# A change to a kernel

A Trainium2 kernel in raw Bass. Each change is traced through the code before it is run; then its result is given, and at the end why.

## The inputs

From the reference program:

~~~python
kernel_name = 'mk_prb_d1_jaxref_r8_0e0523'
~~~

The reference program's inputs, by name, type and shape:

~~~text
L0_attn_x: float32 [32, 256, 128]
L0_attn_Wq: float32 [128, 128]
L0_attn_bq: float32 [128]
L0_attn_Wk: float32 [128, 128]
L0_attn_bk: float32 [128]
L0_attn_Wv: float32 [128, 128]
L0_attn_bv: float32 [128]
L0_attn_Wl: float32 [128, 128]
L0_attn_bl: float32 [128]
L0_attn_Wo: float32 [128, 128]
L0_attn_bo: float32 [128]
L0_ffn_gate_w: float32 [128, 8]
L0_ffn_gate_b: float32 [8]
L0_ffn_w1: float32 [8, 128, 512]
L0_ffn_b1: float32 [8, 512]
L0_ffn_w2: float32 [8, 512, 128]
L0_ffn_b2: float32 [8, 128]
L0_ffn_ln_g: float32 [128]
L0_ffn_ln_b: float32 [128]
~~~

## The kernel

This version passes the check below.

~~~python
from contextlib import ExitStack
import numpy as np
import concourse.bass as bass
from concourse import mybir
from concourse.alu_op_type import AluOpType as ALU
F32 = mybir.dt.float32
F32R = mybir.dt.float32r
ACT = mybir.ActivationFunctionType
AX = mybir.AxisListType
P = 128
D = 128
SEQ = 256
BLK = 512
T = BLK // P
H = 16
HD = D // H
PL = H // 4
E = 8
FF = 512
FC = FF // P
NCH = E * FC
EPS = 1e-5
TEMP = 0.9
SCALE = 1.0 / float(np.sqrt(HD))
RING = 10
HRING = 4
LAG = 8
GATE_LAG = 2
DVE_CHUNKS = (0, 2, 4, 6)
PSLOTS = 2
UNITS = H
MAX0 = 10
GT_AT = 2
NORM_AT = 6
WO_AT = 10
STORE_AT = 18
MT_AT = 28
STAGE = 6
DOWN_AT = (-1, -1, -1, 0, 1, 2, 3, 4)
ACCT_AT = 6
XT_AT = 8
Q_AT = 11
K_AT = 11
GEXP_AT = 13
UP0_AT = 13
def build(nc, x, wq, bq, wk, bk, wv, bv, wl, wlp, bl, blp, wo, bo, gate_w, gate_b, w1, b1t, w2, b2t,
          ln_g, ln_b, out):
    NB = x.shape[0] * x.shape[1] // BLK
    x_blk = x.rearrange("(b s) (p u) d -> b p s (u d)", s=2, u=2)
    out_blk = out.rearrange("(b s) (p u) d -> b p s (u d)", s=2, u=2)
    with ExitStack() as ctx:
        def sb(name, shape, dt=F32):
            return ctx.enter_context(nc.sbuf_tensor(name, shape, dt))
        def ps(name, shape):
            return ctx.enter_context(nc.psum_tensor(name, shape, F32))
        def sem(name):
            return ctx.enter_context(nc.semaphore(name))
        q_dram = nc.dram_tensor("q_dram", [4, 32, PL, BLK], F32).ap()
        k_dram = nc.dram_tensor("k_dram", [4, 32, PL, BLK], F32).ap()
        m_dram = nc.dram_tensor("m_dram", [4, PL, BLK], F32).ap()
        g_dram = nc.dram_tensor("g_dram", [E, BLK], F32).ap()
        o_dram = nc.dram_tensor("o_dram", [4, 32, PL, BLK], F32).ap()
        w1_hi, w1_lo = sb("w1_hi", [P, NCH, P], F32R), sb("w1_lo", [P, NCH, P], F32R)
        w2_hi, w2_lo = sb("w2_hi", [P, NCH, P], F32R), sb("w2_lo", [P, NCH, P], F32R)
        wq_hi, wq_lo = sb("wq_hi", [P, D], F32R), sb("wq_lo", [P, D], F32R)
        wk_hi, wk_lo = sb("wk_hi", [P, D], F32R), sb("wk_lo", [P, D], F32R)
        wv_hi, wv_lo = sb("wv_hi", [P, D], F32R), sb("wv_lo", [P, D], F32R)
        gw_hi, gw_lo = sb("gw_hi", [P, E], F32R), sb("gw_lo", [P, E], F32R)
        wo_sb = sb("wo_sb", [P, D])
        cols = sb("cols", [P, 4])
        bv_col = sb("bv_col", [P, 1])
        b1_sb = sb("b1_sb", [P, NCH])
        b2_sb = sb("b2_sb", [P, E])
        gb_bc = sb("gb_bc", [P, E])
        v_bias = sb("v_bias", [P, D])
        res_bias = sb("res_bias", [P, D])
        lng_bc = sb("lng_bc", [P, D])
        ident = sb("ident", [P, P])
        gw_raw = sb("gw_raw", [P, E])
        before = sb("before", [P, E, E])
        pause = sb("pause", [P, 1])
        half = sb("half", [P, T])
        x_sb = sb("x_sb", [P, T, D])
        stats, mv, vare, rstd = sb("stats", [P, T, 6]), sb("mv", [P, T, 2]), sb("vare", [P, T]), sb("rstd", [P, T])
        xn = sb("xn", [P, T, D])
        xT = sb("xT", [P, 2, BLK], F32R)
        Qs, Ks = sb("Qs", [P, PL, BLK], F32R), sb("Ks", [P, PL, BLK], F32R)
        V1 = sb("V1", [P, T, H, 2 * HD])
        mx = sb("mx", [P, T, H])
        mT = sb("mT", [H, BLK], F32R)
        prob = sb("prob", [P, PSLOTS, 2, BLK])
        o_sb = sb("o_sb", [P, PL, BLK])
        num, den = sb("num", [P, BLK]), sb("den", [P, BLK])
        xres, base = sb("xres", [P, T, D]), sb("base", [P, T, D])
        z0 = sb("z0", [P, T, E])
        z, gexp, gate = sb("z", [P, T, E]), sb("gexp", [P, T, E]), sb("gate", [P, T, E])
        keep, gmax, gsum = sb("keep", [P, T, E]), sb("gmax", [P, T]), sb("gsum", [P, T])
        cmp_a, cmp_b = sb("cmp_a", [P, T, E, E]), sb("cmp_b", [P, T, E, E])
        gT = sb("gT", [E, BLK])
        G = sb("G", [P, E, BLK])
        h = sb("h", [P, HRING, BLK])
        h_hi, h_lo = sb("h_hi", [P, RING, BLK], F32R), sb("h_lo", [P, RING, BLK], F32R)
        q_hl, k_hl = h_hi[:, STAGE:STAGE + 2, :], h_hi[:, STAGE + 2:STAGE + 4, :]
        y_g, accT = sb("y_g", [P, BLK]), sb("accT", [P, BLK])
        stats2, mv2, vare2, rstd2 = sb("stats2", [P, T, 6]), sb("mv2", [P, T, 2]), sb("vare2", [P, T]), sb("rstd2", [P, T])
        fin = sb("fin", [P, T, D])
        up_ps = ps("up_ps", [P, 2, BLK])
        y_ps = ps("y_ps", [P, 2, BLK])
        s_ps = ps("s_ps", [P, 2, 2, BLK])
        a_ps, b_ps = y_ps[:, 0, :], y_ps[:, 1, :]
        mT_ps = s_ps[0:H, 0, 0, :]
        w_in = sem("w_in")
        stage_in = [sem("stage_in0"), sem("stage_in1")]
        w_ready = [sem(f"w_ready{n}") for n in range(4)]
        small_ready = sem("small_ready")
        const_ready = sem("const_ready")
        dve_const = sem("dve_const")
        setup_pe = sem("setup_pe")
        x_in = sem("x_in")
        ln1_step = sem("ln1_step")
        rstd_ready = sem("rstd_ready")
        xn_ready = sem("xn_ready")
        xres_ready = sem("xres_ready")
        xT_ps_ready = sem("xT_ps_ready")
        xT_step = sem("xT_step")
        qkvg_ps = sem("qkvg_ps")
        strips_set = sem("strips_set")
        strips_stored = sem("strips_stored")
        qk_split = sem("qk_split")
        v_ready = sem("v_ready")
        z_step = sem("z_step")
        keep_step = sem("keep_step")
        qk_stored = sem("qk_stored")
        qk_loaded = [sem("qk_loaded0"), sem("qk_loaded1")]
        scores_ready = sem("scores_ready")
        max_done = sem("max_done")
        mT_ps_ready = sem("mT_ps_ready")
        mT_ready = sem("mT_ready")
        m_stored = sem("m_stored")
        m_loaded = sem("m_loaded")
        exp_done = sem("exp_done")
        av_done = sem("av_done")
        o_out = sem("o_out")
        o_stored = sem("o_stored")
        o_loaded = sem("o_loaded")
        norm_step = sem("norm_step")
        wo_ps_ready = sem("wo_ps_ready")
        base_ready = sem("base_ready")
        gexp_ready = sem("gexp_ready")
        gate_step = sem("gate_step")
        gT_ps_ready = sem("gT_ps_ready")
        gT_ready = sem("gT_ready")
        g_stored = sem("g_stored")
        g_loaded = sem("g_loaded")
        up_done = sem("up_done")
        gelu_done = sem("gelu_done")
        lo_done = sem("lo_done")
        split_step = sem("split_step")
        down_done = sem("down_done")
        acc_step = sem("acc_step")
        accT_ps_ready = sem("accT_ps_ready")
        ln2_step = sem("ln2_step")
        rstd2_ready = sem("rstd2_ready")
        fin_step = sem("fin_step")
        out_done = sem("out_done")
        W_SMALL = 16 * 18
        LN1, LN2, ZST, KEEP, GST, NORM = 3, 4, 3, 6, 4, 2
        ACC = 2 * E
        def unit(n):
            return n // 4, n % 2 * 2, n // 2 % 2
        def gelus(b, n):
            return b * (2 * NCH - len(DVE_CHUNKS)) + 2 * (n + 1) - sum(m <= n for m in DVE_CHUNKS)
        def lows(b, n):
            return b * (NCH - len(DVE_CHUNKS)) + n + 1 - sum(m <= n for m in DVE_CHUNKS)
        def split_of(b, n):
            if n in DVE_CHUNKS:
                return split_step, b * 2 * len(DVE_CHUNKS) + 2 * DVE_CHUNKS.index(n) + 2
            return lo_done, lows(b, n)
        def split_w(engine, n):
            stage = G[:, 4 * (n % 2):4 * (n % 2) + 4, :].rearrange("p a (b c) -> p (a b) c", c=P)
            hi, lo = ((w1_hi, w1_lo), (w2_hi, w2_lo))[n // 2]
            at = slice(16 * (n % 2), 16 * (n % 2) + 16)
            engine.wait_ge(stage_in[n % 2], 16 * (n // 2) + 16)
            engine.tensor_copy(hi[:, at, :], stage).then_inc(w_ready[n], 1)
            engine.wait_ge(w_ready[n], 1)
            engine.tensor_tensor(lo[:, at, :], stage, hi[:, at, :].bitcast(F32), ALU.subtract).then_inc(w_ready[n], 1)
        def has_max_unit(n):
            return MAX0 <= n < MAX0 + UNITS
        w1_v = w1.rearrange("e d f -> d e f")
        w2_v = w2.rearrange("e (c p) d -> p (e c) d", p=P)
        halves = [w1_v[:, 0:4, :], w1_v[:, 4:8, :], w2_v[:, 0:16, :], w2_v[:, 16:32, :]]
        block = ctx.enter_context(nc.Block())
        @block.sync
        def _(sp):
            sp.dma_start(x_sb[:, :, :].rearrange("p (s u) d -> p s (u d)", s=2), x_blk[0]).then_inc(x_in, 16)
            for dst, src in ((cols[:, 0:1], bq), (cols[:, 1:2], bk), (cols[:, 2:3], blp), (bv_col[:, :], bv),
                             (xn[:, 0, :], wq), (xn[:, 1, :], wk), (xn[:, 2, :], wv), (xn[:, 3, :], wl),
                             (xres[:, 0, :], wlp)):
                sp.dma_start(dst, src).then_inc(w_in, 16)
            for n in range(2):
                sp.dma_start(G[:, 4 * n:4 * n + 4, :], halves[n]).then_inc(stage_in[n], 16)
            def store_qk():
                for dram, t, src in ((q_dram, q_hl, (0, 0, 1)), (k_dram, k_hl, (0, 1, 0))):
                    for c in range(3):
                        sp.dma_start(dram[:, 8 * c:8 * c + 8, :, :].rearrange("j r g n -> (r g) j n"),
                                     t[:, src[c], :].bitcast(F32)).then_inc(qk_stored, 16)
            def load_qk(side):
                planes = slice(side * PL // 2, (side + 1) * PL // 2)
                for strips, dram in ((Qs, q_dram), (Ks, k_dram)):
                    sp.dma_start(strips[:, planes, :].bitcast(F32),
                                 dram[:, :, planes, :].rearrange("j r g n -> (j r) g n")).then_inc(qk_loaded[side], 16)
            def load_g():
                sp.dma_start(G[:, :, :], g_dram.partition_broadcast(P)).then_inc(g_loaded, 16)
            def store_o(planes):
                sp.dma_start(o_dram[:, :, planes, :].rearrange("j r g n -> (j r) g n"), o_sb[:, planes, :]).then_inc(o_stored, 16)
            def block_moves(b, x_next, last=False):
                s = (lambda v: v) if isinstance(b, int) else sp.snap
                w_1, w_16, w_split, w_qks = s(b + 1), s(b * 16 + 16), s(b * 4 + 8), s(b * 96 + 192)
                w_ohalf, w_olast, w_o2 = s(b * 4 + 2), s(b * 4 + 4), s(b * 32 + 32)
                w_acc, w_scores = s(b * ACC + ACC), s(b * 2 * UNITS + 2 * UNITS)
                w_gT, w_g = s(b + 2), s(b * 16 + 32)
                sp.wait_ge(xres_ready, w_1)
                sp.dma_start(x_sb[:, :, :].rearrange("p (s u) d -> p s (u d)", s=2), x_next).then_inc(x_in, 16)
                sp.wait_ge(mT_ready, w_1)
                sp.dma_start(m_dram.rearrange("j g n -> (j g) n"), mT[:, :].bitcast(F32)).then_inc(m_stored, 16)
                sp.wait_ge(m_stored, w_16)
                sp.dma_start(Qs[24:P:32, :, :].bitcast(F32), m_dram).then_inc(m_loaded, 16)
                sp.wait_ge(o_out, w_ohalf)
                store_o(slice(0, PL // 2))
                if not last:
                    sp.wait_ge(qk_split, w_split)
                    store_qk()
                sp.wait_ge(o_out, w_olast)
                store_o(slice(PL // 2, PL))
                sp.wait_ge(o_stored, w_o2)
                sp.dma_start(num[:, :], o_dram[:, 0:8, :, :].rearrange("j r g n -> (r g) j n")).then_inc(o_loaded, 16)
                sp.dma_start(den[:, :], o_dram[:, 8:16, :, :].rearrange("j r g n -> (r g) j n")).then_inc(o_loaded, 16)
                if not last:
                    sp.wait_ge(qk_stored, w_qks)
                    sp.wait_ge(scores_ready, w_scores)
                    load_qk(0)
                    sp.wait_ge(gT_ready, w_gT)
                    sp.dma_start(g_dram, gT[:, :]).then_inc(g_stored, 16)
                    sp.wait_ge(g_stored, w_g)
                    sp.wait_ge(acc_step, w_acc)
                    load_g()
                    load_qk(1)
            sp.wait_ge(qk_split, 4)
            store_qk()
            sp.wait_ge(gT_ready, 1)
            sp.dma_start(g_dram, gT[:, :]).then_inc(g_stored, 16)
            sp.wait_ge(qk_stored, 96)
            sp.wait_ge(strips_stored, 128)
            load_qk(0)
            load_qk(1)
            sp.wait_ge(g_stored, 16)
            for n in range(4):
                sp.wait_ge(w_ready[n], 2)
            load_g()
            block_moves(0, x_blk[1])
            with sp.Fori(0, NB - 2) as i:
                block_moves(i + 1, x_blk[2:NB][i])
            block_moves(NB - 1, x_blk[NB - 1], last=True)
        @block.gpsimd
        def _(pool):
            nc.gpsimd.memset(ident[:, :], 0.0)
            nc.gpsimd.memset(before[:, :, :], 1.0)
            nc.gpsimd.memset(half[:, :], -0.5).then_inc(const_ready, 1)
            pool.wait_ge(const_ready, 1)
            nc.gpsimd.affine_select(out=ident[:, :], in_=ident[:, :], compare_op=ALU.not_equal, fill=1.0,
                                    base=0, pattern=[[-1, P]], channel_multiplier=1).then_inc(const_ready, 1)
            nc.gpsimd.affine_select(out=before[:, :, :], in_=before[:, :, :], compare_op=ALU.is_gt, fill=0.0,
                                    base=0, pattern=[[1, E], [-1, E]], channel_multiplier=0).then_inc(const_ready, 1)
            pool.wait_ge(const_ready, 3)
            def rstd_of(b):
                pool.wait_ge(ln1_step, b * LN1 + 3)
                nc.gpsimd.tensor_tensor(rstd[:, :], vare[:, :], half[:, :], ALU.pow).then_inc(rstd_ready, 1)
            def residual(b, first):
                if not first:
                    pool.wait_ge(base_ready, b)
                pool.wait_ge(x_in, b * 16 + 16)
                nc.gpsimd.tensor_tensor(xres[:, :, :], x_sb[:, :, :], res_bias[:, :].unsqueeze(1).broadcast_to((P, T, D)),
                                        ALU.add).then_inc(xres_ready, 1)
            def low_part(b, n):
                pool.wait_ge(gelu_done, gelus(b, n))
                if n >= RING:
                    pool.wait_ge(down_done, b * NCH + n - RING + 1)
                nc.gpsimd.tensor_tensor(h_lo[:, n % RING, :], h[:, n % HRING, :], h_hi[:, n % RING, :].bitcast(F32),
                                        ALU.subtract).then_inc(lo_done, 1)
            def rstd2_of(b):
                pool.wait_ge(ln2_step, b * LN2 + 3)
                nc.gpsimd.tensor_tensor(rstd2[:, :], vare2[:, :], half[:, :], ALU.pow).then_inc(rstd2_ready, 1)
            def scale(b):
                pool.wait_ge(ln2_step, b * LN2 + 4)
                nc.gpsimd.tensor_tensor(fin[:, :, :], fin[:, :, :], lng_bc[:, :].unsqueeze(1).broadcast_to((P, T, D)),
                                        ALU.mult).then_inc(fin_step, 1)
            def add_base(b):
                pool.wait_ge(base_ready, b + 1)
                pool.wait_ge(fin_step, b * 2 + 1)
                nc.gpsimd.tensor_tensor(fin[:, :, :], fin[:, :, :], base[:, :, :], ALU.add).then_inc(fin_step, 1)
            def turn(b, first):
                for n in range(NCH):
                    if n not in DVE_CHUNKS:
                        low_part(b, n)
                    if n == WO_AT + 1:
                        if not first:
                            add_base(b - 1)
                        residual(b, first)
                rstd_of(b + 1)
                rstd2_of(b)
                scale(b)
            rstd_of(0)
            for n in (1, 3):
                split_w(nc.gpsimd, n)
            pool.wait_ge(small_ready, 1)
            turn(0, True)
            with pool.Fori(1, NB) as i:
                turn(i, False)
            add_base(NB - 1)
        @block.scalar
        def _(act):
            for dst, src in ((wo_sb[:, :], wo), (gw_raw[:, :], gate_w), (b1_sb[:, :], b1t),
                             (b2_sb[:, :], b2t), (gb_bc[:, :], gate_b.partition_broadcast(P)),
                             (xres[:, 1, :], bl.partition_broadcast(P)), (res_bias[:, :], bo.partition_broadcast(P)),
                             (xres[:, 2, :], ln_b.partition_broadcast(P)), (lng_bc[:, :], ln_g.partition_broadcast(P))):
                act.dma_start(dst, src).then_inc(w_in, 16)
            act.wait_ge(strips_set, 1)
            for dram in (q_dram, k_dram):
                for j in range(4):
                    act.dma_start(dram[j, 24:32], Ks[0:8, :, :].bitcast(F32)).then_inc(strips_stored, 16)
            act.wait_ge(small_ready, 1)
            def gate_exp(b):
                act.wait_ge(z_step, b * ZST + 2)
                nc.scalar.activation(gexp[:, :, :], z0[:, :, :], ACT.Exp, scale=1.0 / TEMP).then_inc(gexp_ready, 1)
            def softmax_exp(b, n):
                act.wait_ge(scores_ready, b * 2 * UNITS + UNITS + n + 1)
                if n >= PSLOTS:
                    act.wait_ge(av_done, b * UNITS + n - PSLOTS + 1)
                nc.scalar.activation(prob[:, n % PSLOTS], s_ps[:, n % 2], ACT.Exp, scale=SCALE).then_inc(exp_done, 1)
            def gelu(b, n, stage_free):
                act.wait_ge(up_done, b * NCH + n + 1)
                if n >= HRING:
                    act.wait_ge(*split_of(b, n - HRING))
                nc.scalar.activation(h[:, n % HRING, :], up_ps[:, n % 2, :], ACT.Gelu, bias=b1_sb[:, n:n + 1]).then_inc(gelu_done, 1)
                if n in DVE_CHUNKS:
                    return
                if n == STAGE + 1:
                    act.wait_ge(*stage_free)
                if n >= RING:
                    act.wait_ge(down_done, b * NCH + n - RING + 1)
                nc.scalar.activation(h_hi[:, n % RING, :], up_ps[:, n % 2, :], ACT.Gelu, bias=b1_sb[:, n:n + 1]).then_inc(gelu_done, 1)
            def store_out(b):
                act.wait_ge(fin_step, b * 2 + 2)
                act.dma_start(out_blk[b], fin[:, :, :].rearrange("p (s u) d -> p s (u d)", s=2)).then_inc(out_done, 16)
            def turn(b, first):
                for n in range(NCH):
                    gelu(b, n, (qk_stored, b * 96 + 96))
                    if n == STORE_AT and not first:
                        store_out(b - 1)
                for n in range(UNITS):
                    softmax_exp(b, n)
                    if n == GEXP_AT:
                        gate_exp(b + 1)
            for n in range(2):
                act.wait_ge(w_ready[n], 2)
                act.dma_start(G[:, 4 * n:4 * n + 4, :].rearrange("p a (b c) -> p (a b) c", c=P),
                              halves[2 + n]).then_inc(stage_in[n], 16)
            gate_exp(0)
            turn(0, True)
            with act.Fori(1, NB) as i:
                turn(i, False)
            store_out(NB - 1)
            act.wait_ge(out_done, 16 * NB)
        @block.vector
        def _(dve):
            def setup():
                count = [0]
                def step(ins):
                    count[0] += 1
                    ins.then_inc(dve_const, 1)
                def stepped():
                    dve.wait_ge(dve_const, count[0])
                nc.vector.memset(Ks[:, :, :].bitcast(F32), -1.0).then_inc(strips_set, 1)
                nc.vector.memset(up_ps[:, :, :], 0.0)
                step(nc.vector.memset(V1[:, :, :, HD:2 * HD], 1.0))
                dve.wait_ge(w_in, W_SMALL)
                step(nc.vector.tensor_copy(base[:, 0, :], bv_col[:, :].broadcast_to((P, D))))
                assert count[0] == 2
                nc.vector.tensor_copy(wq_hi[:, :], xn[:, 0, :])
                step(nc.vector.tensor_copy(gw_hi[:, :], gw_raw[:, :]))
                stepped()
                nc.vector.tensor_tensor(wq_lo[:, :], xn[:, 0, :], wq_hi[:, :].bitcast(F32), ALU.subtract)
                nc.vector.tensor_tensor(gw_lo[:, :], gw_raw[:, :], gw_hi[:, :].bitcast(F32), ALU.subtract)
                nc.vector.tensor_tensor(res_bias[:, :], res_bias[:, :], xres[:, 2, :], ALU.add)
                dve.wait_ge(setup_pe, 1)
                nc.vector.tensor_copy(base[:, 1:3, :], a_ps[:, 0:2 * D].rearrange("p (a b) -> p a b", a=2)).then_inc(dve_const, 1)
                count[0] += 1
                assert count[0] == 4
                dve.wait_ge(setup_pe, 2)
                nc.vector.tensor_copy(wk_hi[:, :], b_ps[:, 0:D])
                step(nc.vector.tensor_copy(wv_hi[:, :], b_ps[:, D:2 * D]))
                stepped()
                nc.vector.tensor_tensor(wk_lo[:, :], b_ps[:, 0:D], wk_hi[:, :].bitcast(F32), ALU.subtract)
                nc.vector.tensor_tensor(wv_lo[:, :], b_ps[:, D:2 * D], wv_hi[:, :].bitcast(F32), ALU.subtract)
                nc.vector.tensor_tensor(v_bias[:, :], b_ps[:, 2 * D:3 * D], xres[:, 1, :], ALU.add)
                nc.vector.tensor_tensor(cols[:, 3:4], b_ps[:, 3 * D:3 * D + 1], cols[:, 2:3], ALU.add).then_inc(small_ready, 1)
                dve.wait_ge(small_ready, 1)
            def norm_stats(b, src, st, agg, ve, steps, per):
                for t in range(T):
                    last = nc.vector.bn_stats(st[:, t, :], src(t))
                last.then_inc(steps, 1)
                dve.wait_ge(steps, b * per + 1)
                nc.vector.memset(pause[:, :], 0.0)
                for t in range(T):
                    last = nc.vector.bn_aggr(agg[:, t, :], st[:, t, :])
                last.then_inc(steps, 1)
                dve.wait_ge(steps, b * per + 2)
                nc.vector.tensor_scalar(ve[:, :], agg[:, :, 1], EPS, None, ALU.add).then_inc(steps, 1)
            def ln1_stats(b):
                dve.wait_ge(x_in, b * 16 + 16)
                norm_stats(b, lambda t: x_sb[:, t, :], stats, mv, vare, ln1_step, LN1)
            def ln1_apply(b):
                dve.wait_ge(rstd_ready, b + 1)
                for t in range(T):
                    last = nc.vector.tensor_scalar(xn[:, t, :], x_sb[:, t, :], mv[:, t, 0:1], rstd[:, t:t + 1],
                                                   ALU.subtract, ALU.mult)
                last.then_inc(xn_ready, 1)
            def take_xT(b):
                dve.wait_ge(xT_ps_ready, b + 1)
                nc.vector.tensor_copy(xT[:, 0, :], b_ps).then_inc(xT_step, 1)
                dve.wait_ge(xT_step, b * 2 + 1)
                nc.vector.tensor_tensor(xT[:, 1, :], b_ps, xT[:, 0, :].bitcast(F32), ALU.subtract).then_inc(xT_step, 1)
            def split_qk(b):
                for m, (ps_, bias, hl) in enumerate(((a_ps, cols[:, 0:1], q_hl), (b_ps, cols[:, 3:4], k_hl))):
                    dve.wait_ge(qkvg_ps, b * 4 + 2 * m + 1)
                    nc.vector.tensor_scalar(hl[:, 0, :], ps_, bias, None, ALU.add).then_inc(qk_split, 1)
                    dve.wait_ge(qk_split, b * 4 + 2 * m + 1)
                    nc.vector.scalar_tensor_tensor(hl[:, 1, :], ps_, bias, hl[:, 0, :].bitcast(F32), ALU.add,
                                                   ALU.subtract).then_inc(qk_split, 1)
            def take_v(b):
                dve.wait_ge(qkvg_ps, b * 4 + 4)
                nc.vector.tensor_tensor(V1[:, :, :, 0:HD], a_ps.rearrange("p (t h d) -> p t h d", t=T, h=H),
                                        v_bias[:, :].rearrange("p (h d) -> p h d", h=H).unsqueeze(1).broadcast_to((P, T, H, HD)),
                                        ALU.add).then_inc(v_ready, 1)
            def take_logits(b):
                dve.wait_ge(qkvg_ps, b * 4 + 2)
                nc.vector.tensor_tensor(z[:, :, :], b_ps[:, 0:T * E].rearrange("p (t e) -> p t e", t=T),
                                        gb_bc[:, :].unsqueeze(1).broadcast_to((P, T, E)), ALU.add).then_inc(z_step, 1)
                dve.wait_ge(z_step, b * ZST + 1)
                nc.vector.tensor_reduce(gmax[:, :], z[:, :, :], axis=AX.X, op=ALU.max).then_inc(keep_step, 1)
                dve.wait_ge(keep_step, b * KEEP + 1)
                nc.vector.tensor_tensor(z0[:, :, :], z[:, :, :], gmax[:, :].unsqueeze(2).broadcast_to((P, T, E)),
                                        ALU.subtract).then_inc(z_step, 1)
            def rank(b):
                mine = z[:, :, :].unsqueeze(3).broadcast_to((P, T, E, E))
                other = z[:, :, :].unsqueeze(2).broadcast_to((P, T, E, E))
                nc.vector.tensor_tensor(cmp_a[:, :, :, :], other, mine, ALU.is_equal).then_inc(keep_step, 1)
                nc.vector.tensor_tensor(cmp_b[:, :, :, :], other, mine, ALU.is_gt).then_inc(keep_step, 1)
                dve.wait_ge(keep_step, b * KEEP + 2)
                nc.vector.tensor_tensor(cmp_a[:, :, :, :].rearrange("p t e f -> p t (e f)"),
                                        cmp_a[:, :, :, :].rearrange("p t e f -> p t (e f)"),
                                        before[:, :, :].rearrange("p e f -> p (e f)").unsqueeze(1).broadcast_to((P, T, E * E)),
                                        ALU.mult).then_inc(keep_step, 1)
                dve.wait_ge(keep_step, b * KEEP + 4)
                nc.vector.tensor_tensor(cmp_a[:, :, :, :], cmp_a[:, :, :, :], cmp_b[:, :, :, :], ALU.add).then_inc(keep_step, 1)
                dve.wait_ge(keep_step, b * KEEP + 5)
                nc.vector.tensor_reduce(keep[:, :, :], cmp_a[:, :, :, :], axis=AX.X, op=ALU.add).then_inc(keep_step, 1)
                dve.wait_ge(keep_step, b * KEEP + 6)
                nc.vector.tensor_scalar(keep[:, :, :], keep[:, :, :], 1.5, None, ALU.is_lt).then_inc(z_step, 1)
            def take_max(b, n):
                g, j, s = unit(n)
                dve.wait_ge(scores_ready, b * 2 * UNITS + n + 1)
                heads = slice(4 * j + g, 4 * j + g + 5, 4)
                nc.vector.tensor_reduce(mx[:, 2 * s:2 * s + 2, heads].rearrange("p u j -> p j u"),
                                        s_ps[:, n % 2].rearrange("p j (u k) -> p j u k", u=2),
                                        axis=AX.X, op=ALU.max).then_inc(max_done, 1)
            def take_mT(b, first):
                dve.wait_ge(mT_ps_ready, b + 1)
                if not first:
                    dve.wait_ge(m_stored, b * 16)
                nc.vector.tensor_copy(mT[:, :], mT_ps).then_inc(mT_ready, 1)
            def gates(b):
                dve.wait_ge(gexp_ready, b + 1)
                dve.wait_ge(z_step, b * ZST + 3)
                nc.vector.tensor_tensor(gexp[:, :, :], gexp[:, :, :], keep[:, :, :], ALU.mult).then_inc(gate_step, 1)
                dve.wait_ge(gate_step, b * GST + 1)
                nc.vector.tensor_reduce(gsum[:, :], gexp[:, :, :], axis=AX.X, op=ALU.add).then_inc(gate_step, 1)
                dve.wait_ge(gate_step, b * GST + 2)
                nc.vector.reciprocal(gsum[:, :], gsum[:, :]).then_inc(gate_step, 1)
                dve.wait_ge(gate_step, b * GST + 3)
                nc.vector.tensor_tensor(gate[:, :, :], gexp[:, :, :], gsum[:, :].unsqueeze(2).broadcast_to((P, T, E)),
                                        ALU.mult).then_inc(gate_step, 1)
            def take_gT(b, first):
                dve.wait_ge(gT_ps_ready, b + 1)
                if not first:
                    dve.wait_ge(g_stored, b * 16)
                nc.vector.tensor_copy(gT[:, :], b_ps[0:E, :]).then_inc(gT_ready, 1)
            def take_o(b, g, first):
                dve.wait_ge(av_done, b * UNITS + 4 * g + 4)
                if g == 0 and not first:
                    dve.wait_ge(o_stored, b * 32)
                nc.vector.tensor_copy(o_sb[:, g, :], up_ps[:, g % 2, :]).then_inc(o_out, 1)
            def attn_norm(b):
                dve.wait_ge(o_loaded, b * 32 + 32)
                nc.vector.reciprocal(den[:, :], den[:, :]).then_inc(norm_step, 1)
                dve.wait_ge(norm_step, b * NORM + 1)
                nc.vector.tensor_tensor(num[:, :], num[:, :], den[:, :], ALU.mult).then_inc(norm_step, 1)
            def attn_add(b, base_used):
                dve.wait_ge(wo_ps_ready, b + 1)
                dve.wait_ge(xres_ready, b + 1)
                dve.wait_ge(*base_used)
                nc.vector.tensor_tensor(base[:, :, :], b_ps.rearrange("p (t d) -> p t d", t=T), xres[:, :, :],
                                        ALU.add).then_inc(base_ready, 1)
            def split_h(b, n, stage_free):
                if n == STAGE:
                    dve.wait_ge(*stage_free)
                dve.wait_ge(gelu_done, gelus(b, n))
                nc.vector.tensor_copy(h_hi[:, n % RING, :], h[:, n % HRING, :]).then_inc(split_step, 1)
                dve.wait_ge(split_step, split_of(b, n)[1] - 1)
                nc.vector.tensor_tensor(h_lo[:, n % RING, :], h[:, n % HRING, :], h_hi[:, n % RING, :].bitcast(F32),
                                        ALU.subtract).then_inc(split_step, 1)
            def gate_y(b, e):
                if e == 0:
                    dve.wait_ge(g_loaded, b * 16 + 16)
                dve.wait_ge(down_done, b * NCH + FC * (e + 1))
                if e >= 2:
                    dve.wait_ge(acc_step, b * ACC + 2 * e - 1)
                dst = accT[:, :] if e == 0 else y_g[:, :]
                nc.vector.scalar_tensor_tensor(dst, y_ps[:, e % 2, :], b2_sb[:, e:e + 1], G[:, e, :], ALU.add, ALU.mult).then_inc(acc_step, 1)
            def add_y(b, e):
                if e == 0:
                    return
                dve.wait_ge(acc_step, b * ACC + 2 * e)
                nc.vector.tensor_tensor(accT[:, :], accT[:, :], y_g[:, :], ALU.add).then_inc(acc_step, 2 if e == E - 1 else 1)
            def ln2_stats(b):
                dve.wait_ge(accT_ps_ready, b + 1)
                norm_stats(b, lambda t: a_ps[:, t * D:(t + 1) * D], stats2, mv2, vare2, ln2_step, LN2)
            def ln2_apply(b, first):
                dve.wait_ge(rstd2_ready, b + 1)
                if not first:
                    dve.wait_ge(out_done, b * 16)
                for t in range(T):
                    last = nc.vector.tensor_scalar(fin[:, t, :], a_ps[:, t * D:(t + 1) * D], mv2[:, t, 0:1],
                                                   rstd2[:, t:t + 1], ALU.subtract, ALU.mult)
                last.then_inc(ln2_step, 1)
            def turn(b, first):
                for n in range(NCH):
                    if n == 1:
                        take_v(b)
                    if n == GT_AT:
                        take_gT(b, first)
                    if n in DVE_CHUNKS:
                        split_h(b, n, (qk_stored, b * 96 + 96))
                    if n == NORM_AT and not first:
                        attn_norm(b - 1)
                    if n == WO_AT and not first:
                        attn_add(b - 1, (lo_done, lows(b, 1)))
                    e, at = divmod(n - LAG - GATE_LAG - FC, FC)
                    if e >= 0 and at == 0:
                        gate_y(b, e)
                    if has_max_unit(n):
                        take_max(b, n - MAX0)
                    if e >= 0 and at == 0:
                        add_y(b, e)
                    if n == MT_AT:
                        take_mT(b, first)
                for e in (E - 3, E - 2):
                    gate_y(b, e)
                    add_y(b, e)
                ln1_stats(b + 1)
                take_o(b, 0, first)
                gate_y(b, E - 1)
                add_y(b, E - 1)
                ln1_apply(b + 1)
                ln2_stats(b)
                take_o(b, 1, first)
                ln2_apply(b, first)
                take_xT(b + 1)
                take_o(b, 2, first)
                take_logits(b + 1)
                split_qk(b + 1)
                take_o(b, 3, first)
                rank(b + 1)
                gates(b + 1)
            ln1_stats(0)
            split_w(nc.vector, 0)
            setup()
            ln1_apply(0)
            take_xT(0)
            take_logits(0)
            split_qk(0)
            rank(0)
            gates(0)
            split_w(nc.vector, 2)
            turn(0, True)
            with dve.Fori(1, NB) as i:
                turn(i, False)
            attn_norm(NB - 1)
            attn_add(NB - 1, (fin_step, 2 * NB - 1))
        @block.tensor
        def _(pe):
            def split_product(dst, w_hi, w_lo, m_hi, m_lo, first=True, last=True):
                nc.tensor.matmul(dst, w_hi, m_hi, start=first, stop=False)
                nc.tensor.matmul(dst, w_lo, m_hi, start=False, stop=False)
                return nc.tensor.matmul(dst, w_hi, m_lo, start=False, stop=last)
            def setup():
                pe.wait_ge(const_ready, 3)
                pe.wait_ge(w_in, W_SMALL)
                nc.tensor.transpose(a_ps[:, 0:D], xn[:, 1, :], ident[:, :])
                nc.tensor.transpose(a_ps[:, D:2 * D], xn[:, 2, :], ident[:, :]).then_inc(setup_pe, 1)
                pe.wait_ge(dve_const, 4)
                nc.tensor.matmul(b_ps[:, 0:D], base[:, 1, :], xres[:, 0, :], start=True, stop=True)
                nc.tensor.matmul(b_ps[:, D:2 * D], base[:, 2, :], xn[:, 3, :], start=True, stop=True)
                nc.tensor.matmul(b_ps[:, 2 * D:3 * D], base[:, 0, :], xn[:, 3, :], start=True, stop=True)
                nc.tensor.matmul(b_ps[:, 3 * D:3 * D + 1], xres[:, 0, :], cols[:, 1:2], start=True, stop=True).then_inc(setup_pe, 1)
                pe.wait_ge(small_ready, 1)
            def make_xT(b):
                pe.wait_ge(xn_ready, b + 1)
                for t in range(T):
                    last = nc.tensor.transpose(b_ps[:, t * P:(t + 1) * P], xn[:, t, :], ident[:, :])
                last.then_inc(xT_ps_ready, 1)
            def make_q_logits(b, a_ps_used=None):
                pe.wait_ge(xT_step, b * 2 + 2)
                if a_ps_used is not None:
                    pe.wait_ge(*a_ps_used)
                split_product(a_ps, wq_hi[:, :], wq_lo[:, :], xT[:, 0, :], xT[:, 1, :]).then_inc(qkvg_ps, 1)
                for t in range(T):
                    tok = slice(t * P, (t + 1) * P)
                    last = split_product(b_ps[:, t * E:(t + 1) * E], xT[:, 0, tok], xT[:, 1, tok], gw_hi[:, :], gw_lo[:, :])
                last.then_inc(qkvg_ps, 1)
            def make_k(b):
                pe.wait_ge(z_step, b * ZST + 1)
                split_product(b_ps, wk_hi[:, :], wk_lo[:, :], xT[:, 0, :], xT[:, 1, :]).then_inc(qkvg_ps, 1)
            def make_v(b):
                pe.wait_ge(qk_split, b * 4 + 2)
                for t in range(T):
                    tok = slice(t * P, (t + 1) * P)
                    last = split_product(a_ps[:, tok], xT[:, 0, tok], xT[:, 1, tok], wv_hi[:, :], wv_lo[:, :])
                last.then_inc(qkvg_ps, 1)
            def max_scores(b, n):
                g, j, s = unit(n)
                if n == 0:
                    pe.wait_ge(qk_loaded[0], b * 32 + 32)
                if n == UNITS // 2:
                    pe.wait_ge(qk_loaded[1], b * 32 + 32)
                if n >= 2:
                    pe.wait_ge(max_done, b * UNITS + n - 1)
                for u in range(2):
                    for d in range(2):
                        rows = slice(32 * (j + d), 32 * (j + d) + 24)
                        last = nc.tensor.matmul(s_ps[:, n % 2, d, u * SEQ:(u + 1) * SEQ],
                                                Qs[rows, g, s * SEQ + u * P:s * SEQ + (u + 1) * P],
                                                Ks[rows, g, s * SEQ:(s + 1) * SEQ], start=True, stop=True)
                last.then_inc(scores_ready, 1)
            def make_mT(b):
                pe.wait_ge(max_done, b * UNITS + UNITS)
                for t in range(T):
                    last = nc.tensor.transpose(mT_ps[:, t * P:(t + 1) * P], mx[:, t, :], ident[:, :])
                last.then_inc(mT_ps_ready, 1)
            def soft_scores(b, n):
                g, j, s = unit(n)
                if n == 0:
                    pe.wait_ge(m_loaded, b * 16 + 16)
                if n >= 2:
                    pe.wait_ge(exp_done, b * UNITS + n - 1)
                for u in range(2):
                    for d in range(2):
                        rows = slice(32 * (j + d), 32 * (j + d) + 25)
                        last = nc.tensor.matmul(s_ps[:, n % 2, d, u * SEQ:(u + 1) * SEQ],
                                                Ks[rows, g, s * SEQ + u * P:s * SEQ + (u + 1) * P],
                                                Qs[rows, g, s * SEQ:(s + 1) * SEQ], start=True, stop=True)
                last.then_inc(scores_ready, 1)
            def weigh(b, n):
                g, j, s = unit(n)
                if n % 4 == 0 and g >= 2:
                    pe.wait_ge(o_out, b * PL + g - 1)
                pe.wait_ge(exp_done, b * UNITS + n + 1)
                for u in range(2):
                    for d in range(2):
                        rows = slice(32 * (j + d), 32 * (j + d) + 2 * HD)
                        last = nc.tensor.matmul(up_ps[rows, g % 2, s * SEQ:(s + 1) * SEQ], V1[:, 2 * s + u, 4 * (j + d) + g, :],
                                                prob[:, n % PSLOTS, d, u * SEQ:(u + 1) * SEQ], start=u == 0, stop=u == 1)
                last.then_inc(av_done, 1)
            def make_gT(b):
                pe.wait_ge(gate_step, b * GST + 4)
                pe.wait_ge(qk_split, b * 4 + 4)
                for t in range(T):
                    last = nc.tensor.transpose(b_ps[0:E, t * P:(t + 1) * P], gate[:, t, :], ident[:, :])
                last.then_inc(gT_ps_ready, 1)
            def attn_out(b, b_ps_used):
                pe.wait_ge(norm_step, b * NORM + 2)
                pe.wait_ge(*b_ps_used)
                for t in range(T):
                    last = nc.tensor.matmul(b_ps[:, t * D:(t + 1) * D], num[:, t * P:(t + 1) * P], wo_sb[:, :],
                                            start=True, stop=True)
                last.then_inc(wo_ps_ready, 1)
            def up(b, n, bank_free=None):
                if bank_free is not None:
                    pe.wait_ge(*bank_free)
                elif n >= 2:
                    pe.wait_ge(gelu_done, gelus(b, n - 2))
                split_product(up_ps[:, n % 2, :], w1_hi[:, n, :], w1_lo[:, n, :], xT[:, 0, :], xT[:, 1, :]).then_inc(up_done, 1)
            def down(b, n, first):
                e, c = n // FC, n % FC
                pe.wait_ge(*split_of(b, n))
                if n == 0:
                    pe.wait_ge(v_ready, b + 1)
                if c == 0 and e == 1:
                    pe.wait_ge(*((gT_ready, 1) if first else (base_ready, b)))
                if c == 0 and e >= 2:
                    pe.wait_ge(acc_step, b * ACC + max(1, 2 * (e - 2)))
                split_product(y_ps[:, e % 2, :], w2_hi[:, n, :], w2_lo[:, n, :], h_hi[:, n % RING, :], h_lo[:, n % RING, :],
                              first=c == 0, last=c == FC - 1).then_inc(down_done, 1)
            def make_accT(b):
                pe.wait_ge(acc_step, b * ACC + ACC)
                for t in range(T):
                    last = nc.tensor.transpose(a_ps[:, t * D:(t + 1) * D], accT[:, t * P:(t + 1) * P], ident[:, :])
                last.then_inc(accT_ps_ready, 1)
            def turn(b, first):
                def deferred(n):
                    for m, at in enumerate(DOWN_AT):
                        if at == n:
                            down(b, NCH - LAG + m, first)
                for n in range(NCH):
                    if first and n == NCH // 2:
                        pe.wait_ge(w_ready[1], 2)
                    if n == 1:
                        up(b, n, None if first else (o_out, b * PL))
                        make_v(b)
                    if n > 1:
                        up(b, n)
                    if n == GT_AT:
                        make_gT(b)
                    if has_max_unit(n):
                        max_scores(b, n - MAX0)
                    if first and n in (LAG, LAG + NCH // 2):
                        pe.wait_ge(w_ready[2 + (n - LAG) // (NCH // 2)], 2)
                    if n >= LAG:
                        down(b, n - LAG, first)
                    if n == WO_AT and not first:
                        attn_out(b - 1, (gT_ready, b + 1))
                    if n == MT_AT:
                        make_mT(b)
                deferred(-1)
                soft_scores(b, 0)
                soft_scores(b, 1)
                for n in range(UNITS):
                    if n + 2 < UNITS:
                        soft_scores(b, n + 2)
                    weigh(b, n)
                    deferred(n)
                    if n == ACCT_AT:
                        make_accT(b)
                    if n == XT_AT:
                        make_xT(b + 1)
                    if n == Q_AT:
                        make_q_logits(b + 1, (ln2_step, b * LN2 + LN2))
                    if n == K_AT:
                        make_k(b + 1)
                    if n == UP0_AT:
                        up(b + 1, 0, (o_out, b * PL + PL - 1))
            setup()
            make_xT(0)
            make_q_logits(0)
            make_k(0)
            pe.wait_ge(w_ready[0], 2)
            up(0, 0)
            turn(0, True)
            with pe.Fori(1, NB) as i:
                turn(i, False)
            attn_out(NB - 1, (qk_split, NB * 4 + 4))
def kernel(**inputs):
    import concourse.bacc as _bacc
    from concourse import mybir as _mybir
    from concourse.bass_utils import run_bass_kernel_spmd as _run
    a = {n: np.ascontiguousarray(v) for n, v in inputs.items()}
    chan = np.arange(D).reshape(4, PL, HD).transpose(2, 1, 0).reshape(-1)
    laid = {
        "x": a["L0_attn_x"],
        "wq": a["L0_attn_Wq"][:, chan], "bq": a["L0_attn_bq"][chan].reshape(D, 1),
        "wk": a["L0_attn_Wk"], "bk": a["L0_attn_bk"].reshape(D, 1),
        "wv": a["L0_attn_Wv"], "bv": a["L0_attn_bv"].reshape(D, 1),
        "wl": a["L0_attn_Wl"], "wlp": a["L0_attn_Wl"][:, chan],
        "bl": a["L0_attn_bl"], "blp": a["L0_attn_bl"][chan].reshape(D, 1),
        "wo": a["L0_attn_Wo"][chan, :], "bo": a["L0_attn_bo"],
        "gate_w": a["L0_ffn_gate_w"], "gate_b": a["L0_ffn_gate_b"],
        "w1": a["L0_ffn_w1"], "b1t": a["L0_ffn_b1"].reshape(NCH, P).T,
        "w2": a["L0_ffn_w2"], "b2t": a["L0_ffn_b2"].T,
        "ln_g": a["L0_ffn_ln_g"], "ln_b": a["L0_ffn_ln_b"],
    }
    nc = _bacc.Bacc("TRN2", target_bir_lowering=False, num_devices=1)
    arrays, args = {}, []
    for name, v in laid.items():
        v = np.ascontiguousarray(v)
        arrays["in_" + name] = v
        args.append(nc.dram_tensor("in_" + name, v.shape, _mybir.dt.from_np(v.dtype), kind="ExternalInput").ap())
    out = nc.dram_tensor("out", a["L0_attn_x"].shape, _mybir.dt.float32, kind="ExternalOutput").ap()
    build(nc, *args, out)
    r = _run(nc, [arrays], core_ids=[0])
    return r.results[0]["out"]
~~~

## The check

Each version is built for the chip and then run in the instruction-level simulator with its race detector on. The run must end, and the outputs must be finite and agree with the reference within bounds. A version can fail by a data race, a semaphore race, a deadlock, NaN or inf, wrong values, a read of memory that it has not written, or a refusal by the build. The simulator fills memory that was never written with NaN and refuses most reads of bytes that still belong to an earlier tile.

## Change 1, to the kernel above

~~~diff
--- before.py
+++ after.py
@@ -38,10 +38,10 @@
 STAGE = 6
 DOWN_AT = (-1, -1, -1, 0, 1, 2, 3, 4)
 ACCT_AT = 6
-XT_AT = 8
-Q_AT = 11
-K_AT = 11
-GEXP_AT = 13
+XT_AT = 7
+Q_AT = 10
+K_AT = 10
+GEXP_AT = 14
 UP0_AT = 13
 def build(nc, x, wq, bq, wk, bk, wv, bv, wl, wlp, bl, blp, wo, bo, gate_w, gate_b, w1, b1t, w2, b2t,
           ln_g, ln_b, out):
@@ -583,12 +583,12 @@
                 rank(b + 1)
                 gates(b + 1)
             ln1_stats(0)
-            split_w(nc.vector, 0)
             setup()
             ln1_apply(0)
             take_xT(0)
             take_logits(0)
             split_qk(0)
+            split_w(nc.vector, 0)
             rank(0)
             gates(0)
             split_w(nc.vector, 2)
~~~

### Trace

1. The diff, in order.
   - Hunk 1: `XT_AT` 8→7 moves `make_xT` (writes `b_ps`, bumps `xT_ps_ready`). `Q_AT` and `K_AT` 11→10 move `make_q_logits` and `make_k` (`a_ps`, `b_ps`, `qkvg_ps`). `GEXP_AT` 13→14 moves `gate_exp` on the scalar queue (`z0`, `gexp`, `gexp_ready`).
   - Hunk 2: `split_w(nc.vector, 0)` moves from before `setup()` to after `split_qk(0)` (`G`, `w1_hi`, `w1_lo`, `w_ready[0]`).

2. XT_AT. Does `make_xT(b+1)` at n=7 overwrite a `y_ps` bank 1 still being read? It waits `xn_ready >= b+1`, raised by the last `ln1_apply(b+1)` instruction. In vector order that follows `gate_y(b, 7)`, the last reader of bank 1, and `add_y(b, 7)`, which waits `acc_step` at `b*16+14`, the count that `gate_y(b, 7)` brings. So that read has completed.
   Can `xn_ready` arrive by n=7? `ln1_apply` needs `take_o(b,0)` (`av_done` 4, from weigh 3) and `gate_y` 7 (downs through `deferred(4)`). Both are issued before n=7. This closes.

3. Q_AT. `make_q_logits(b+1, (ln2_step, b*4+4))` at n=10 waits `xT_step` and `ln2_step`. In vector order these come from `ln2_apply` and `take_xT`, after `take_o(b,1)`, which needs `av_done` 8 for b=0: weigh 7, already issued. `ln2_stats` needs `accT_ps_ready`, issued at n=6. `take_xT(b+1)` needs `xT_ps_ready`, issued at n=7. Both waits are met, and `qkvg_ps` for block 1 reaches 4+2=6.

4. K_AT. `make_k(b+1)`, directly after it at n=10, begins `pe.wait_ge(z_step, b * ZST + 1)` with the argument b+1. For the first turn (b=0) that is `z_step >= 4`. Who raises it? Block 0 gives three increments: two in `take_logits(0)`, one at the end of `rank(0)`. The fourth is the first increment of `take_logits(1)`.

5. Can the vector queue reach `take_logits(1)` while PE stands at n=10? The end of the vector turn reads `take_xT(b + 1)`, `take_o(b, 2, first)`, `take_logits(b + 1)`. `take_o(0, 2)` starts with `dve.wait_ge(av_done, b * UNITS + 4 * g + 4)`, which is 0+8+4=12. `av_done` rises by one per `weigh`.
   The PE loop body is `soft_scores(b, n + 2)`, `weigh(b, n)`, `deferred(n)`, then the placed calls. At n=10, weigh 0 to 10 are issued: `av_done` can reach 11, not 12. The twelfth comes from `weigh(b, 11)`, in the next trip.

6. Could PE pass `make_k` anyway? The `z_step` wait precedes the three matmuls on PE's own instruction stream. The Trainium skill (TensorE page) says that MATMULs stay in program order and only LDWEIGHTS is pulled ahead, so weigh 11 cannot overtake a blocked `make_k`. The vector queue is strict FIFO by the same page, so `take_logits(1)` cannot overtake `take_o(0,2)`. The cycle is PE `make_k(1)` → `z_step` 4 → vector `take_o(0,2)` → `av_done` 12 → PE `weigh(0,11)`, behind `make_k(1)`.

7. Check against the former position: with `K_AT = 11`, weigh 11 is issued before `make_k` in trip 11, so `av_done` reaches 12 and the chain resolves. The move by one trip crosses exactly that boundary.

8. GEXP_AT. `gate_exp(b+1)` after softmax_exp 14 waits `z_step` 2 of the next block. Weigh 11 needs `exp_done` 12, earlier on the scalar queue. Its consumer `gates` follows `take_o(b,3)`, which needs weigh 15 and hence exp 15, after `gate_exp`. No cycle of its own arises.

9. Hunk 2: does the later split stall startup? `split_w(0)` waits `stage_in[0] >= 16`, from an early sync DMA. Consumers are `pe.wait_ge(w_ready[0], 2)`, which follows `make_k(0)`, and scalar's reload of `G`, which precedes `gate_exp(0)`. `make_k(0)` needs only `take_logits(0)`; `gates(0)`, which needs `gexp_ready`, runs after the moved split. `split_w(2)` waits `stage_in[0] >= 32` and still follows. The moved pair keeps its own `w_ready` wait between copy and subtract, and G slot 0 is reloaded only after `w_ready[0]` reaches 2. `setup()` reads no `w1` bytes. Startup therefore completes and turn 0 is reached.

10. Weighing: only step 5's cycle is a fault. It needs no unlucky timing: it occurs in the first turn, where scalar also stops once it needs a further `av_done` or `scores_ready`. The forecast is that the run stops in block 0 with PE waiting on `z_step` and vector on `av_done`, before any output is stored.

Verdict before the run: it deadlocks (chance of passing: 2 in 100).

### Result

The version deadlocked.

~~~text
DeadlockException: Deadlock detected!
simulate(): machine quiescent with 53 timeline(s) still parked — deadlock:
  core 0 I-1398: parked on SemWait { wait: SyncWait { sync_type: semaphore, id: 135, ant_name: Some("av_done"), wait_mode: sem_ge_imm, wait_value: Some(12), wait_reg: None }, receive_overhead_ns: 7 }
  core 0 I-2359: parked on SemWait { wait: SyncWait { sync_type: semaphore, id: 123, ant_name: Some("z_step"), wait_mode: sem_ge_imm, wait_value: Some(4), wait_reg: None }, receive_overhead_ns: 29 }
[cut]
~~~

## Trying a fix

Step 5 found it: I-1398, `av_done` 12, is the vector queue in `take_o(0, 2)`; I-2359, `z_step` 4, is PE in `make_k(1)`, ahead of `weigh(0, 11)`. The line `K_AT = 10` is the fault; `make_k` must follow weigh 11, while `Q_AT = 10` may stay.

~~~diff
--- before.py
+++ after.py
@@ -41,5 +41,5 @@
 XT_AT = 7
 Q_AT = 10
-K_AT = 10
+K_AT = 11
 GEXP_AT = 14
 UP0_AT = 13
~~~

With weigh 11 issued before `make_k`, `av_done` reaches 12 and `take_logits(1)` raises `z_step` to 4. `make_q_logits` at 10 needs only `take_xT` and `ln2_apply`, which lie before `take_o(0, 2)` and need `av_done` 8. Between the two calls only `soft_scores` and `weigh` run, on other banks. The remaining risk is a fault in the moved `gate_exp` or `split_w` that the deadlock hid; their waits look complete. Chance of passing: 95 in 100.

The patched version passed the check.

The run confirms that `K_AT = 11` alone cures the deadlock with `Q_AT = 10` kept; on a chip the patched version was not run. It gives up the earlier place of `make_k`. Another place would be the vector turn: `take_logits(b + 1)` ahead of `take_o(b, 2, first)` would let `K_AT = 10` stay, but was not run. The other moves passed together, none tested alone.

## Why change 1 failed

The deciding rule is the code's waits plus program order on each queue; the Trainium skill's TensorE page keeps MATMULs in order and makes the vector queue strict FIFO. Before the change, trip 11 issued `weigh(b, 11)` ahead of `make_k`, and that order protected the pair. A chip running the failing version's streams would hang as well (not run).

The trace in hindsight. Steps 4 to 6 decided it and hold. Step 9 lists "Consumers are `pe.wait_ge(w_ready[0], 2)`" and scalar's reload, which omits a third: sync's `for n in range(4): sp.wait_ge(w_ready[n], 2)` before `load_g()`. It changes nothing, since `w_ready[0]` still reaches 2. Step 2 gives the wait of `make_xT(b+1)` as `xn_ready >= b+1`. With the argument b+1, the line `pe.wait_ge(xn_ready, b + 1)` asks for b+2, which is the count that `ln1_apply(b+1)` brings, so that step's conclusion stands. The patched version keeps `XT_AT = 7`, `Q_AT = 10`, `GEXP_AT = 14` and the later `split_w(nc.vector, 0)`, so the simulator accepts together the moves cleared in steps 2, 3, 8 and 9.

To carry over. When a call that waits on another engine's result is moved earlier in its queue, check every wait standing before that result on the other engine's queue. The increments that such a wait counts must not come from an instruction behind the moved call, nor from a third engine that itself waits for one.
